# A change to a kernel

A Trainium2 kernel in raw Bass. Each change is traced through the code before it is run; then its result is given, and at the end why.

## The inputs

From the reference program:

~~~python
kernel_name = 'mk_adj_resnorm_d2_adj_r2_2b12ed'
_drawn_inputs = setup_inputs
def setup_inputs(seed: int=0):
    np.random.seed(seed)
    _w = jnp.asarray
    def _rec_inputs():
        import jax
        import jax.numpy as jnp
        _gk = jax.random.key(seed)
        x = -0.000929 + 1 * jax.random.normal(jax.random.fold_in(_gk, 1), (2048, 128), jnp.float32)
        _w = (1.0 + jnp.arange(2048, dtype=jnp.float32)) ** (-0.5)
        _w = _w / _w.mean()
        _pij = jnp.clip(0.000976562 * _w[:, None] * _w[None, :], 0.0, 1.0)
        _a = jax.random.uniform(jax.random.fold_in(_gk, 2), (2048, 2048)) < _pij
        _a = jnp.logical_or(_a, jnp.eye(2048, dtype=bool))
        _af = _a.astype(jnp.float32)
        _af = _af * jax.random.uniform(jax.random.fold_in(_gk, 3), (2048, 2048), jnp.float32, 0.05, 1)
        adj = _af
        return (x, adj)
    x, adj = _rec_inputs()
    def _L0_gnn_setup():
        import jax, jax.numpy as jnp
        import numpy as np
        N = 4096
        D = 128
        key = jax.random.key(seed)
        kx, ka, kw1, kw2 = jax.random.split(key, 4)
        x = jax.random.normal(kx, (N, D), dtype=jnp.float32)
        A = jax.random.uniform(ka, (N, N), dtype=jnp.float32)
        s = 0.05
        W1 = jax.random.normal(kw1, (D, D), dtype=jnp.float32) * s
        b1 = jnp.zeros((D,), dtype=jnp.float32)
        W2 = jax.random.normal(kw2, (D, D), dtype=jnp.float32) * s
        b2 = jnp.zeros((D,), dtype=jnp.float32)
        return {'x': x, 'A': A, 'W1': W1, 'b1': b1, 'W2': W2, 'b2': b2}
    _L0_gnn_all = _L0_gnn_setup()
    _L0_gnn_in = {k: v for k, v in _L0_gnn_all.items() if k in ('W1', 'b1', 'W2', 'b2')}
    del _L0_gnn_all
    def _L1_gnn_setup():
        import jax, jax.numpy as jnp
        import numpy as np
        N = 4096
        F_IN = 128
        FILTERS = 128
        EDGE_PROB = 0.004
        key = jax.random.key(seed)
        k_x, k_a, k_w1, k_w2, k_w3 = jax.random.split(key, 5)
        x = jax.random.normal(k_x, (N, F_IN), dtype=jnp.float32)
        A = (jax.random.uniform(k_a, (N, N)) < EDGE_PROB).astype(jnp.float32)
        scale = 1.0 / np.sqrt(F_IN)
        W1 = jax.random.normal(k_w1, (F_IN, FILTERS), dtype=jnp.float32) * scale
        W2 = jax.random.normal(k_w2, (F_IN, FILTERS), dtype=jnp.float32) * scale
        W3 = jax.random.normal(k_w3, (F_IN, FILTERS), dtype=jnp.float32) * scale
        return {'x': x, 'A': A, 'W1': W1, 'W2': W2, 'W3': W3}
    _L1_gnn_all = _L1_gnn_setup()
    _L1_gnn_in = {k: v for k, v in _L1_gnn_all.items() if k in ('W1', 'W2', 'W3')}
    del _L1_gnn_all
    return {'x': x, 'adj': adj, 'L0_gnn_W1': _L0_gnn_in['W1'], 'L0_gnn_b1': _L0_gnn_in['b1'], 'L0_gnn_W2': _L0_gnn_in['W2'], 'L0_gnn_b2': _L0_gnn_in['b2'], 'L1_gnn_W1': _L1_gnn_in['W1'], 'L1_gnn_W2': _L1_gnn_in['W2'], 'L1_gnn_W3': _L1_gnn_in['W3']}
def setup_inputs(seed=0):
    import zlib
    import numpy as np
    out = dict(_drawn_inputs(seed))
    spreads = {'L0_gnn_b1': (0.0, 0.1), 'L0_gnn_b2': (0.0, 0.1)}
    factors = {}
    for name, (base, spread) in spreads.items():
        noise = np.random.default_rng([zlib.crc32(name.encode()), seed]).standard_normal(out[name].shape)
        drawn = base * np.exp(spread * noise) if base else spread * noise
        out[name] = jnp.asarray(drawn.astype(out[name].dtype))
    for name, factor in factors.items():
        out[name] = (out[name] * factor).astype(out[name].dtype)
    return out
~~~

## The kernel

This version passes the check below.

~~~python
from contextlib import ExitStack
import concourse.bass as bass
from concourse import mybir
P = 128
N = 2048
D = 128
TILES = N // P
CHUNK = 512
CHUNKS = N // CHUNK
TPC = CHUNK // P
GROUPS = 4
STREAMED = TILES // GROUPS - 1
BLOCKS = GROUPS * STREAMED
RING = 4
HOPS = 5
NORMED = (1, 4)
HALVES = 2
EPS = 1e-5
WIDE = TILES
LIFTS = {2: 0, 3: 1}
X_GROUPS = ((0, 4), (4, 8), (8, 12), (12, 16))
X_SPLIT = (0, 0, 0, 3)
WARM = 12
IN_FLIGHT = 16
F32 = mybir.dt.float32
F32R = mybir.dt.float32r
ALU = mybir.AluOpType
ACT = mybir.ActivationFunctionType
W2, B1, B2 = 0, D, D + 1
V3 = B2 + 1
PARAMS = V3 + D
def streamed(k):
    return k % (STREAMED + 1) != STREAMED
ALL = range(TILES)
TURNS = {2: [(0, range(0, 8)), (1, range(0, 8)), (0, range(8, 12)), (1, range(8, 12)), (0, range(12, 16)),
             (1, range(12, 16)), (2, ALL), (3, ALL)]}
WIDE_AFTER = {(2, 0): 9, (2, 1): 11}
def tile_order(hop):
    return [(hop, c, k) for c, tiles in TURNS.get(hop, [(c, ALL) for c in range(CHUNKS)]) for k in tiles]
def first_of(hop, c):
    return next(k for _, chunk, k in tile_order(hop) if chunk == c)
def all_steps():
    order = [step for hop in range(HOPS) for step in tile_order(hop)]
    after = {order.index((hop, c, TILES - 1)) + WIDE_AFTER.get((hop, c), 5): (hop, c, WIDE)
             for hop in LIFTS for c in range(CHUNKS)}
    steps = []
    for at, step in enumerate(order):
        steps.append(step)
        if at in after:
            steps.append(after[at])
    return steps
STEPS = all_steps()
def end_of(hop, c):
    return STEPS.index((hop, c, TILES - 1)) + 1
def post_step(hop, c):
    return end_of(hop, c) + (8 if (hop, c) == (2, 1) else 4)
BEFORE = [0]
for _, _, _k in STEPS:
    BEFORE.append(BEFORE[-1] + streamed(_k))
ITEMS = BEFORE[-1]
CLOSE = {"stats": (1, 3), "moments": (2, 4), "shift": (4, 6), "apply": (5, 6, 7, 8), "high": 9, "low": 10}
WIDELY = {"stats": (2, 6), "moments": (4, 8), "shift": (6, 10), "apply": (7, 8, 11, 12), "high": 13, "low": 15}
OVERHANG = 12
LIFT_STEP = (1, 2, 0)
def evacuations(n):
    return [(hop, c) for hop in range(HOPS) for c in range(CHUNKS)
            if (hop, c) != (HOPS - 1, CHUNKS - 1) and BEFORE[end_of(hop, c)] + RING == n]
def norm_plan(hop, c):
    return CLOSE if hop == HOPS - 1 or c == CHUNKS - 1 else WIDELY
def norms(n, part, at=None):
    return [(hop, c) for later in range(OVERHANG + RING) for hop, c in posts(n, later) if hop in NORMED
            and later == (norm_plan(hop, c)[part] if at is None else norm_plan(hop, c)[part][at])]
def posts(n, later):
    return [(hop, c) for hop in range(HOPS) for c in range(CHUNKS)
            if (hop, c) != (HOPS - 1, CHUNKS - 1) and BEFORE[post_step(hop, c)] + RING + later == n]
def graph_layers(nc: bass.Bass, a_t, lead_in, x_rows, params, lifts, out_rows):
    with ExitStack() as ctx:
        place = [1152]
        def sb(name, shape, dt=F32):
            at = place[0]
            size = 4
            for n in shape[1:]:
                size *= n
            place[0] += (size + 31) // 32 * 32
            return nc.alloc_sbuf_tensor_at(name, shape, dt, offset=at)
        def psum(name, shape, dt=F32):
            return ctx.enter_context(nc.psum_tensor(name, shape, dt))
        def sem(name):
            return ctx.enter_context(nc.semaphore(name))
        adj = sb("adj", [P, CHUNKS, BLOCKS, CHUNK])
        lead_blocks = range(BLOCKS - 5, BLOCKS)
        lead = nc.alloc_sbuf_tensor_at("lead", [P, 1 + TILES, D], F32, offset=place[0] - len(lead_blocks) * CHUNK * 4)
        resident_high = sb("resident_high", [P, CHUNKS, GROUPS, CHUNK], F32R)
        resident_raw = nc.alloc_sbuf_tensor_at("resident_raw", [P, CHUNKS, GROUPS, CHUNK], F32, offset=place[0])
        resident_low = sb("resident_low", [P, CHUNKS, GROUPS, CHUNK], F32R)
        ring_high = sb("ring_high", [P, RING, CHUNK], F32R)
        ring_low = sb("ring_low", [P, RING, CHUNK], F32R)
        operand_high = sb("operand_high", [P, 2, TILES, D], F32R)
        operand_low = sb("operand_low", [P, 2, TILES, D], F32R)
        nodes = sb("nodes", [P, TILES, D])
        chunk_t = sb("chunk_t", [P, CHUNK])
        par = sb("par", [P, PARAMS])
        lift_high = sb("lift_high", [P, len(LIFTS), D], F32R)
        lift_raw = nc.alloc_sbuf_tensor_at("lift_raw", [P, len(LIFTS), D], F32, offset=place[0])
        lift_low = sb("lift_low", [P, len(LIFTS), D], F32R)
        ident = sb("ident", [P, P])
        stats = sb("stats", [P, TPC, 6])
        moments = sb("moments", [P, TPC, 2])
        variance = sb("variance", [P, TPC])
        exponent = sb("exponent", [P, TPC])
        rstd = sb("rstd", [P, TPC])
        shift = sb("shift", [P, TPC])
        filters = psum("filters", [P, CHUNKS, CHUNK])
        pair = psum("pair", [P, 2, CHUNK])
        turned = psum("turned", [P, TPC, D])
        weighted = psum("weighted", [P, TPC, D])
        adj_in = [[sem(f"adj_in{c}_{n}") for n in range(BLOCKS)] for c in range(CHUNKS)]
        resident_in = [[sem(f"resident_in{c}_{j}") for j in range(GROUPS)] for c in range(CHUNKS)]
        lead_sems = [sem(f"lead_in{g}") for g in range(len(X_GROUPS))]
        first_multiplied = sem("first_multiplied")
        x_in = sem("x_in")
        layer_0_in = sem("layer_0_in")
        lifts_in = sem("lifts_in")
        layer_1_in = sem("layer_1_in")
        warm_ready = sem("warm_ready")
        ident_zero = sem("ident_zero")
        ident_ready = sem("ident_ready")
        high_ready = sem("high_ready")
        low_ready = sem("low_ready")
        high_used = sem("high_used")
        low_used = sem("low_used")
        resident_high_ready = sem("resident_high_ready")
        resident_low_ready = sem("resident_low_ready")
        lift_high_ready = sem("lift_high_ready")
        lift_low_ready = sem("lift_low_ready")
        chunk_summed = sem("chunk_summed")
        chunk_evacuated = sem("chunk_evacuated")
        post_multiplied = sem("post_multiplied")
        operand_high_ready = sem("operand_high_ready")
        operand_low_ready = sem("operand_low_ready")
        residual_added = sem("residual_added")
        stats_ready = sem("stats_ready")
        moments_ready = sem("moments_ready")
        variance_ready = sem("variance_ready")
        exponent_ready = sem("exponent_ready")
        rstd_ready = sem("rstd_ready")
        shift_ready = sem("shift_ready")
        normalised = sem("normalised")
        last_normalised = sem("last_normalised")
        out_stored = sem("out_stored")
        block = ctx.enter_context(nc.Block())
        half_tiles = TPC // HALVES
        last_hop_groups = [slice(c * TPC, (c + 1) * TPC) for c in range(CHUNKS - 1)]
        last_hop_groups += [slice(t, t + half_tiles) for t in range(TILES - TPC, TILES, half_tiles)]
        last_banks = [weighted, turned]
        halves = [slice(h * half_tiles, (h + 1) * half_tiles) for h in range(HALVES)]
        whole_groups = len(NORMED) * CHUNKS - 1
        def sums_of(hop, c):
            if hop in (0, 1, 4):
                return filters[:, c, :]
            if hop == 2:
                return filters[:, 3, :] if c == 2 else pair[:, c % 3, :]
            return pair[:, (c + 1) % 2, :]
        def operands(hop, c):
            return len(X_GROUPS) + hop * CHUNKS + c + 1
        def residuals(hop, c):
            return NORMED.index(hop) * CHUNKS + c + 1
        def half_of(hop, c, half):
            return (residuals(hop, c) - 1) * HALVES + half
        def arrival(c, k):
            j, i = k // (STREAMED + 1), k % (STREAMED + 1)
            if i == STREAMED:
                return resident_in[c][j]
            return adj_in[c][j * STREAMED + i]
        def residents(c, k):
            order = tile_order(0)
            return sum(not streamed(tile) for _, _, tile in order[:order.index((0, c, k)) + 1])
        def product_of(g):
            if g < 2:
                return pair[:, g, :].rearrange("p (t d) -> p t d", d=D)
            return (turned if g == 2 else weighted)[:]
        @block.sync
        def _(sp):
            def load(c, k):
                j, i = k // (STREAMED + 1), k % (STREAMED + 1)
                if i == STREAMED:
                    sp.dma_start(resident_raw[:, c, j, :], a_t[c, :, k, :]).then_inc(arrival(c, k), 16)
                else:
                    sp.dma_start(adj[:, c, j * STREAMED + i, :], a_t[c, :, k, :]).then_inc(arrival(c, k), 16)
            for g in range(1, len(X_GROUPS)):
                part = slice(1 + X_GROUPS[g][0], 1 + X_GROUPS[g][1])
                sp.dma_start(lead[:, part, :], lead_in[:, part, :]).then_inc(lead_sems[g], 16)
            tiles = [(c, k) for hop, c, k in tile_order(0)]
            for n, (c, k) in enumerate(tiles):
                if n == 20:
                    sp.dma_start(par[:, W2:V3], params[:, W2:V3]).then_inc(layer_0_in, 16)
                if n >= IN_FLIGHT:
                    sp.wait_ge(arrival(*tiles[n - IN_FLIGHT]), 16)
                if c == CHUNKS - 1 and k // (STREAMED + 1) * STREAMED + k % (STREAMED + 1) == lead_blocks[0]:
                    sp.wait_ge(first_multiplied, len(X_GROUPS))
                load(c, k)
            sp.dma_start(nodes[:], x_rows[:]).then_inc(x_in, 16)
            sp.dma_start(lift_raw[:], lifts[:]).then_inc(lifts_in, 16)
            sp.dma_start(par[:, V3:], params[:, V3:]).then_inc(layer_1_in, 16)
            for n, tiles in enumerate(last_hop_groups):
                if n < CHUNKS - 1:
                    sp.wait_ge(normalised, (CHUNKS + n + 1) * TPC)
                else:
                    sp.wait_ge(last_normalised, n - CHUNKS + 2)
                sp.dma_start(out_rows[:, tiles, :], nodes[:, tiles, :]).then_inc(out_stored, 16)
            sp.wait_ge(out_stored, 16 * len(last_hop_groups))
        @block.gpsimd
        def _(pool):
            nc.gpsimd.memset(ident[:], 0.0).then_inc(ident_zero, 1)
            pool.wait_ge(ident_zero, 1)
            nc.gpsimd.affine_select(out=ident[:], in_=ident[:], compare_op=ALU.not_equal, fill=1.0, base=0,
                                    pattern=[[-1, P]], channel_multiplier=1).then_inc(ident_ready, 1)
            nc.gpsimd.memset(exponent[:], -0.5).then_inc(exponent_ready, 1)
            pool.wait_ge(exponent_ready, 1)
            for m in range((whole_groups + 1) * HALVES):
                n, half = m // HALVES, m % HALVES
                part = halves[half]
                if n:
                    pool.wait_ge(normalised, (n - 1) * TPC + (half + 1) * half_tiles)
                pool.wait_ge(variance_ready, m + 1)
                nc.gpsimd.tensor_tensor(rstd[:, part], variance[:, part], exponent[:, part], ALU.pow
                                        ).then_inc(rstd_ready, 1)
        @block.tensor
        def _(pe):
            def first_products(g):
                pe.wait_ge(lead_sems[g], 16)
                first, last = X_GROUPS[g]
                for t in range(first, last):
                    done = nc.tensor.matmul(product_of(g)[:, t - first, :], lead[:, 1 + t, :], lead[:, 0, :],
                                            start=True, stop=True)
                done.then_inc(first_multiplied, 1)
            def bank_free(hop, c):
                if hop == 0 and c == 0:
                    pe.wait_ge(operand_low_ready, len(X_GROUPS))
                elif hop in (0, 2, 3) and c > 0:
                    pe.wait_ge(operand_low_ready, operands(hop, c - 1))
                elif hop in NORMED and c > 0:
                    pe.wait_ge(residual_added, residuals(hop, c - 1))
                elif hop == 2:
                    pe.wait_ge(residual_added, CHUNKS)
            def post(hop, c):
                pe.wait_ge(chunk_evacuated, hop * CHUNKS + c + 1)
                if (hop, c) == (1, 0):
                    pe.wait_ge(ident_ready, 1)
                elif (hop, c) == (3, 0):
                    pe.wait_ge(layer_1_in, 16)
                elif (hop, c) == (0, 0):
                    pe.wait_ge(layer_0_in, 16)
                bank_free(hop, c)
                for t in range(TPC):
                    tile = chunk_t[:, t * P:(t + 1) * P]
                    if hop in (0, 3):
                        w = V3 if hop else W2
                        last = nc.tensor.matmul(weighted[:, t, :], tile, par[:, w:w + D], start=True, stop=True)
                    else:
                        last = nc.tensor.transpose(turned[:, t, :], tile, ident[:])
                last.then_inc(post_multiplied, 1)
            def tile_products(hop, c, k, n):
                j, i = k // (STREAMED + 1), k % (STREAMED + 1)
                if k == WIDE:
                    bank = filters[:, c, :]
                    y_high, y_low = lift_high[:, LIFTS[hop], :], lift_low[:, LIFTS[hop], :]
                    first, last = hop == 2, False
                    if (hop, c) == (2, 0):
                        pe.wait_ge(lift_low_ready, 1)
                else:
                    bank = sums_of(hop, c)
                    y_high, y_low = operand_high[:, hop % 2, k, :], operand_low[:, hop % 2, k, :]
                    first, last = k == first_of(hop, c) and hop != 4, k == TILES - 1
                if i < STREAMED:
                    a_high, a_low = ring_high[:, n % RING, :], ring_low[:, n % RING, :]
                    pe.wait_ge(high_ready, n + 1)
                else:
                    a_high, a_low = resident_high[:, c, j, :], resident_low[:, c, j, :]
                    if hop == 0:
                        pe.wait_ge(resident_high_ready, residents(c, k))
                nc.tensor.matmul(bank, y_low, a_high, start=first, stop=False)
                used = nc.tensor.matmul(bank, y_high, a_high, start=False, stop=False)
                if i < STREAMED:
                    used.then_inc(high_used, 1)
                    pe.wait_ge(low_ready, n + 1)
                elif hop == 0:
                    pe.wait_ge(resident_low_ready, residents(c, k))
                used = nc.tensor.matmul(bank, y_high, a_low, start=False, stop=last)
                if i < STREAMED:
                    used.then_inc(low_used, 1)
                if k == TILES - 1:
                    used.then_inc(chunk_summed, 1)
            def warm():
                nc.tensor.matmul(filters[:, 1, 0:P], chunk_t[:, 0:P], chunk_t[:, 0:P], start=True, stop=True)
            pe.wait_ge(warm_ready, 1)
            for _ in range(WARM):
                warm()
            for g in range(len(X_GROUPS)):
                first_products(g)
            n = 0
            known = [0] * HOPS
            for at, (hop, c, k) in enumerate(STEPS):
                for h in range(HOPS):
                    for chunk in range(CHUNKS):
                        if (h, chunk) != (HOPS - 1, CHUNKS - 1) and post_step(h, chunk) == at:
                            post(h, chunk)
                if hop == 0 and c == 0:
                    for g, (first, _) in enumerate(X_GROUPS):
                        if first == k:
                            pe.wait_ge(operand_low_ready, g + 1)
                elif k != WIDE and k // TPC >= known[hop]:
                    known[hop] = k // TPC + 1
                    pe.wait_ge(operand_low_ready, operands(hop - 1, k // TPC))
                tile_products(hop, c, k, n)
                n += streamed(k)
            pe.wait_ge(residual_added, residuals(HOPS - 1, CHUNKS - 2))
            for half in range(HALVES):
                bank = last_banks[half]
                tiles = last_hop_groups[CHUNKS - 1 + half]
                nc.tensor.matmul(bank[:, 0:half_tiles, :], ident[:], nodes[:, tiles, :], start=True, stop=False)
                pe.wait_ge(chunk_evacuated, HOPS * CHUNKS + half)
                for t in range(half_tiles):
                    k = half * half_tiles + t
                    last = nc.tensor.matmul(bank[:, t, :], chunk_t[:, k * P:(k + 1) * P], ident[:],
                                            start=False, stop=(t == half_tiles - 1))
                last.then_inc(post_multiplied, 1)
        @block.scalar
        def _(act):
            def evacuate(hop, c):
                act.wait_ge(chunk_summed, hop * CHUNKS + c + 1)
                if hop or c:
                    act.wait_ge(post_multiplied, hop * CHUNKS + c)
                if hop < 2:
                    if (hop, c) == (0, 0):
                        act.wait_ge(layer_0_in, 16)
                    b = B2 if hop else B1
                    nc.scalar.activation(chunk_t[:], sums_of(hop, c), ACT.Relu, bias=par[:, b:b + 1]
                                         ).then_inc(chunk_evacuated, 1)
                elif hop < 4:
                    nc.scalar.activation(chunk_t[:], sums_of(hop, c), ACT.Copy).then_inc(chunk_evacuated, 1)
                else:
                    nc.scalar.activation(chunk_t[:], sums_of(hop, c), ACT.Copy, scale=1.0 / 3.0
                                         ).then_inc(chunk_evacuated, 1)
            def operand_tiles(hop, c):
                part = slice(c * TPC, (c + 1) * TPC)
                if hop == 1:
                    act.wait_ge(normalised, (c + 1) * TPC)
                    source = nodes[:, part, :]
                else:
                    act.wait_ge(post_multiplied, hop * CHUNKS + c + 1)
                    source = turned[:] if hop == 2 else weighted[:]
                nc.scalar.activation(operand_high[:, (hop + 1) % 2, part, :], source, ACT.Copy
                                     ).then_inc(operand_high_ready, 1)
            def x_tiles(g):
                first, last = X_GROUPS[g]
                act.wait_ge(first_multiplied, g + 1)
                nc.scalar.activation(operand_high[:, 0, first:last, :], product_of(g), ACT.Copy
                                     ).then_inc(operand_high_ready, 1)
            def norm_apply(hop, c, t):
                tile = nodes[:, c * TPC + t, :]
                if t % half_tiles == 0:
                    act.wait_ge(shift_ready, half_of(hop, c, t // half_tiles) + 1)
                nc.scalar.activation(tile, tile, ACT.Identity, bias=shift[:, t:t + 1], scale=rstd[:, t:t + 1]
                                     ).then_inc(normalised, 1)
            def visits(n):
                for hop, c in evacuations(n):
                    evacuate(hop, c)
                for hop, c in posts(n, 0):
                    if hop in (0, 2, 3):
                        operand_tiles(hop, c)
                for t in range(TPC):
                    for hop, c in norms(n, "apply", t):
                        norm_apply(hop, c, t)
                for hop, c in norms(n, "high"):
                    if hop == 1:
                        operand_tiles(hop, c)
            first = slice(0, 1 + X_GROUPS[0][1])
            act.dma_start(lead[:, first, :], lead_in[:, first, :]).then_inc(lead_sems[0], 16)
            n = 0
            for at, (hop, c, k) in enumerate(STEPS):
                j, i = k // (STREAMED + 1), k % (STREAMED + 1)
                for g, step in enumerate(X_SPLIT):
                    if at == step:
                        x_tiles(g)
                if (hop, c, k) == LIFT_STEP:
                    act.wait_ge(lifts_in, 16)
                    nc.scalar.activation(lift_high[:], lift_raw[:], ACT.Copy).then_inc(lift_high_ready, 1)
                if i < STREAMED:
                    visits(n)
                    if n >= RING:
                        act.wait_ge(high_used, n - RING + 1)
                        act.wait_ge(low_ready, n - RING + 1)
                    if k == WIDE:
                        act.wait_ge(chunk_summed, hop * CHUNKS + c + 1)
                        source = sums_of(hop, c)
                    else:
                        if hop == 0:
                            act.wait_ge(arrival(c, k), 16)
                        source = adj[:, c, j * STREAMED + i, :]
                    nc.scalar.activation(ring_high[:, n % RING, :], source, ACT.Copy).then_inc(high_ready, 1)
                    n += 1
                elif hop == 0:
                    act.wait_ge(arrival(c, k), 16)
                    nc.scalar.activation(resident_high[:, c, j, :], resident_raw[:, c, j, :], ACT.Copy
                                         ).then_inc(resident_high_ready, 1)
            for n in range(ITEMS, ITEMS + OVERHANG):
                visits(n)
            act.wait_ge(chunk_summed, HOPS * CHUNKS)
            act.wait_ge(post_multiplied, HOPS * CHUNKS - 1)
            for half in range(HALVES):
                part = slice(half * half_tiles * P, (half + 1) * half_tiles * P)
                nc.scalar.activation(chunk_t[:, part], filters[:, CHUNKS - 1, part], ACT.Copy, scale=1.0 / 3.0
                                     ).then_inc(chunk_evacuated, 1)
        @block.vector
        def _(dve):
            def residual(hop, c):
                group = nodes[:, c * TPC:(c + 1) * TPC, :]
                dve.wait_ge(post_multiplied, hop * CHUNKS + c + 1)
                if (hop, c) == (1, 0):
                    dve.wait_ge(x_in, 16)
                elif (hop, c) == (4, 0):
                    dve.wait_ge(normalised, CHUNKS * TPC)
                nc.vector.tensor_tensor(group, turned[:], group, ALU.add).then_inc(residual_added, 1)
            def norm_stats(hop, c, half, rows):
                for t in range(half_tiles):
                    last = nc.vector.bn_stats(stats[:, half * half_tiles + t, :], rows[:, t, :])
                last.then_inc(stats_ready, 1)
            def norm_moments(hop, c, half):
                m = half_of(hop, c, half)
                part = halves[half]
                dve.wait_ge(stats_ready, m + 1)
                if m >= HALVES:
                    dve.wait_ge(shift_ready, m - HALVES + 1)
                for t in range(half_tiles):
                    t += half * half_tiles
                    last = nc.vector.bn_aggr(moments[:, t, :], stats[:, t, :])
                last.then_inc(moments_ready, 1)
                dve.wait_ge(moments_ready, m + 1)
                nc.vector.tensor_scalar(variance[:, part], moments[:, part, 1], EPS, None, ALU.add
                                        ).then_inc(variance_ready, 1)
            def norm_shift(hop, c, half):
                m = half_of(hop, c, half)
                part = halves[half]
                dve.wait_ge(rstd_ready, m + 1)
                if m >= HALVES:
                    dve.wait_ge(normalised, (m // HALVES - 1) * TPC + (half + 1) * half_tiles)
                nc.vector.scalar_tensor_tensor(shift[:, part], moments[:, part, 0], -1.0, rstd[:, part],
                                               ALU.mult, ALU.mult).then_inc(shift_ready, 1)
            def operand_tiles(hop, c):
                part = slice(c * TPC, (c + 1) * TPC)
                dve.wait_ge(operand_high_ready, operands(hop, c))
                high, low = operand_high[:, (hop + 1) % 2, part, :], operand_low[:, (hop + 1) % 2, part, :]
                source = {1: nodes[:, part, :], 2: turned[:]}.get(hop, weighted[:])
                nc.vector.tensor_tensor(low, source, high.bitcast(F32), ALU.subtract).then_inc(operand_low_ready, 1)
            def x_tiles(g):
                first, last = X_GROUPS[g]
                dve.wait_ge(operand_high_ready, g + 1)
                nc.vector.tensor_tensor(operand_low[:, 0, first:last, :], product_of(g),
                                        operand_high[:, 0, first:last, :].bitcast(F32), ALU.subtract
                                        ).then_inc(operand_low_ready, 1)
            def visits(n):
                for hop, c in posts(n, 0):
                    if hop in NORMED:
                        residual(hop, c)
                for hop, c in posts(n, 1):
                    if hop in (0, 2, 3):
                        operand_tiles(hop, c)
                for half in range(HALVES):
                    for hop, c in norms(n, "stats", half):
                        first = c * TPC + half * half_tiles
                        dve.wait_ge(residual_added, residuals(hop, c))
                        norm_stats(hop, c, half, nodes[:, first:first + half_tiles, :])
                    for hop, c in norms(n, "moments", half):
                        norm_moments(hop, c, half)
                    for hop, c in norms(n, "shift", half):
                        norm_shift(hop, c, half)
                for hop, c in norms(n, "low"):
                    if hop == 1:
                        operand_tiles(hop, c)
            nc.vector.memset(chunk_t[:, 0:P], 0.0).then_inc(warm_ready, 1)
            n = 0
            for at, (hop, c, k) in enumerate(STEPS):
                j, i = k // (STREAMED + 1), k % (STREAMED + 1)
                for g, step in enumerate(X_SPLIT):
                    if at == step:
                        x_tiles(g)
                if (hop, c, k) == LIFT_STEP:
                    dve.wait_ge(lift_high_ready, 1)
                    nc.vector.tensor_tensor(lift_low[:], lift_raw[:], lift_high[:].bitcast(F32), ALU.subtract
                                            ).then_inc(lift_low_ready, 1)
                if i < STREAMED:
                    visits(n)
                    if n >= RING:
                        dve.wait_ge(low_used, n - RING + 1)
                    dve.wait_ge(high_ready, n + 1)
                    source = sums_of(hop, c) if k == WIDE else adj[:, c, j * STREAMED + i, :]
                    nc.vector.tensor_tensor(ring_low[:, n % RING, :], source, ring_high[:, n % RING, :].bitcast(F32),
                                            ALU.subtract).then_inc(low_ready, 1)
                    n += 1
                elif hop == 0:
                    dve.wait_ge(resident_high_ready, residents(c, k))
                    nc.vector.tensor_tensor(resident_low[:, c, j, :], resident_raw[:, c, j, :],
                                            resident_high[:, c, j, :].bitcast(F32), ALU.subtract
                                            ).then_inc(resident_low_ready, 1)
            for n in range(ITEMS, ITEMS + OVERHANG):
                visits(n)
            hop, c = HOPS - 1, CHUNKS - 1
            for half in range(HALVES):
                dve.wait_ge(post_multiplied, HOPS * CHUNKS + half)
                norm_stats(hop, c, half, last_banks[half])
                norm_moments(hop, c, half)
            for half in range(HALVES):
                first = c * TPC + half * half_tiles
                dve.wait_ge(rstd_ready, half_of(hop, c, half) + 1)
                for t in range(half_tiles):
                    at = half * half_tiles + t
                    last = nc.vector.tensor_scalar(nodes[:, first + t, :], last_banks[half][:, t, :],
                                                   moments[:, at, 0:1], rstd[:, at:at + 1], ALU.subtract, ALU.mult)
                last.then_inc(last_normalised, 1)
def kernel(x, adj, L0_gnn_W1, L0_gnn_b1, L0_gnn_W2, L0_gnn_b2, L1_gnn_W1, L1_gnn_W2, L1_gnn_W3):
    import numpy as np
    import concourse.bacc as bacc
    from concourse.bass_utils import run_bass_kernel_spmd
    x, adj = np.asarray(x), np.asarray(adj)
    arrays = {
        "a_t": adj.reshape(CHUNKS, CHUNK, TILES, P).transpose(0, 3, 2, 1),
        "lead_in": np.concatenate([np.asarray(L0_gnn_W1)[:, None, :], x.T.reshape(D, TILES, P)], axis=1),
        "x_rows": x.reshape(TILES, P, D).transpose(1, 0, 2),
        "params": np.concatenate([np.asarray(L0_gnn_W2), np.asarray(L0_gnn_b1)[:, None],
                                  np.asarray(L0_gnn_b2)[:, None], np.asarray(L1_gnn_W3)], axis=1),
        "lifts": np.stack([np.asarray(L1_gnn_W1), np.asarray(L1_gnn_W2)], axis=1),
    }
    arrays = {name: np.ascontiguousarray(a) for name, a in arrays.items()}
    nc = bacc.Bacc("TRN2", target_bir_lowering=False, num_devices=1, dynamic_dma_scratch_size=1024)
    ins = [nc.dram_tensor(name, a.shape, F32, kind="ExternalInput").ap() for name, a in arrays.items()]
    out_rows = nc.dram_tensor("out_rows", (P, TILES, D), F32, kind="ExternalOutput").ap()
    graph_layers(nc, *ins, out_rows)
    r = run_bass_kernel_spmd(nc, [arrays], core_ids=[0])
    return np.asarray(r.results[0]["out_rows"]).transpose(1, 0, 2).reshape(N, D)
~~~

## The check

Each version is built for the chip and then run in the instruction-level simulator with its race detector on. The run must end, and the outputs must be finite and agree with the reference within bounds. A version can fail by a data race, a semaphore race, a deadlock, NaN or inf, wrong values, a read of memory that it has not written, or a refusal by the build. The simulator fills memory that was never written with NaN and refuses most reads of bytes that still belong to an earlier tile.

## Change 1, to the kernel above

~~~diff
--- before.py
+++ after.py
@@ -19,8 +19,9 @@
 WIDE = TILES
 LIFTS = {2: 0, 3: 1}
 X_GROUPS = ((0, 4), (4, 8), (8, 12), (12, 16))
-X_SPLIT = (0, 0, 0, 3)
-WARM = 12
+X_SPLIT = (0, 0, 1, 3)
+LEAD = 2
+WARM = 7
 IN_FLIGHT = 16
 F32 = mybir.dt.float32
 F32R = mybir.dt.float32r
@@ -60,6 +61,7 @@
 ITEMS = BEFORE[-1]
 CLOSE = {"stats": (1, 3), "moments": (2, 4), "shift": (4, 6), "apply": (5, 6, 7, 8), "high": 9, "low": 10}
 WIDELY = {"stats": (2, 6), "moments": (4, 8), "shift": (6, 10), "apply": (7, 8, 11, 12), "high": 13, "low": 15}
+PIECES = (slice(0, 2), slice(2, 3), slice(3, 4))
 OVERHANG = 12
 LIFT_STEP = (1, 2, 0)
 def evacuations(n):
@@ -116,6 +118,7 @@
         weighted = psum("weighted", [P, TPC, D])
         adj_in = [[sem(f"adj_in{c}_{n}") for n in range(BLOCKS)] for c in range(CHUNKS)]
         resident_in = [[sem(f"resident_in{c}_{j}") for j in range(GROUPS)] for c in range(CHUNKS)]
+        lead_first = sem("lead_first")
         lead_sems = [sem(f"lead_in{g}") for g in range(len(X_GROUPS))]
         first_multiplied = sem("first_multiplied")
         x_in = sem("x_in")
@@ -150,9 +153,6 @@
         out_stored = sem("out_stored")
         block = ctx.enter_context(nc.Block())
         half_tiles = TPC // HALVES
-        last_hop_groups = [slice(c * TPC, (c + 1) * TPC) for c in range(CHUNKS - 1)]
-        last_hop_groups += [slice(t, t + half_tiles) for t in range(TILES - TPC, TILES, half_tiles)]
-        last_banks = [weighted, turned]
         halves = [slice(h * half_tiles, (h + 1) * half_tiles) for h in range(HALVES)]
         whole_groups = len(NORMED) * CHUNKS - 1
         def sums_of(hop, c):
@@ -165,6 +165,8 @@
             return len(X_GROUPS) + hop * CHUNKS + c + 1
         def residuals(hop, c):
             return NORMED.index(hop) * CHUNKS + c + 1
+        def last_tiles(piece):
+            return slice(TILES - TPC + PIECES[piece].start, TILES - TPC + PIECES[piece].stop)
         def half_of(hop, c, half):
             return (residuals(hop, c) - 1) * HALVES + half
         def arrival(c, k):
@@ -187,8 +189,8 @@
                     sp.dma_start(resident_raw[:, c, j, :], a_t[c, :, k, :]).then_inc(arrival(c, k), 16)
                 else:
                     sp.dma_start(adj[:, c, j * STREAMED + i, :], a_t[c, :, k, :]).then_inc(arrival(c, k), 16)
-            for g in range(1, len(X_GROUPS)):
-                part = slice(1 + X_GROUPS[g][0], 1 + X_GROUPS[g][1])
+            for g, (first, last) in enumerate(X_GROUPS):
+                part = slice(1 + (first or LEAD), 1 + last)
                 sp.dma_start(lead[:, part, :], lead_in[:, part, :]).then_inc(lead_sems[g], 16)
             tiles = [(c, k) for hop, c, k in tile_order(0)]
             for n, (c, k) in enumerate(tiles):
@@ -202,13 +204,15 @@
             sp.dma_start(nodes[:], x_rows[:]).then_inc(x_in, 16)
             sp.dma_start(lift_raw[:], lifts[:]).then_inc(lifts_in, 16)
             sp.dma_start(par[:, V3:], params[:, V3:]).then_inc(layer_1_in, 16)
-            for n, tiles in enumerate(last_hop_groups):
-                if n < CHUNKS - 1:
-                    sp.wait_ge(normalised, (CHUNKS + n + 1) * TPC)
-                else:
-                    sp.wait_ge(last_normalised, n - CHUNKS + 2)
+            for c in range(CHUNKS - 1):
+                tiles = slice(c * TPC, (c + 1) * TPC)
+                sp.wait_ge(normalised, (CHUNKS + c + 1) * TPC)
                 sp.dma_start(out_rows[:, tiles, :], nodes[:, tiles, :]).then_inc(out_stored, 16)
-            sp.wait_ge(out_stored, 16 * len(last_hop_groups))
+            for piece in range(1, len(PIECES)):
+                tiles = last_tiles(piece)
+                sp.wait_ge(last_normalised, piece)
+                sp.dma_start(out_rows[:, tiles, :], nodes[:, tiles, :]).then_inc(out_stored, 16)
+            sp.wait_ge(out_stored, 16 * (CHUNKS - 1 + len(PIECES)))
         @block.gpsimd
         def _(pool):
             nc.gpsimd.memset(ident[:], 0.0).then_inc(ident_zero, 1)
@@ -217,7 +221,7 @@
                                     pattern=[[-1, P]], channel_multiplier=1).then_inc(ident_ready, 1)
             nc.gpsimd.memset(exponent[:], -0.5).then_inc(exponent_ready, 1)
             pool.wait_ge(exponent_ready, 1)
-            for m in range((whole_groups + 1) * HALVES):
+            for m in range(whole_groups * HALVES):
                 n, half = m // HALVES, m % HALVES
                 part = halves[half]
                 if n:
@@ -225,12 +229,20 @@
                 pool.wait_ge(variance_ready, m + 1)
                 nc.gpsimd.tensor_tensor(rstd[:, part], variance[:, part], exponent[:, part], ALU.pow
                                         ).then_inc(rstd_ready, 1)
+            pool.wait_ge(normalised, whole_groups * TPC)
+            for piece, part in enumerate(PIECES):
+                pool.wait_ge(variance_ready, whole_groups * HALVES + piece + 1)
+                nc.gpsimd.tensor_tensor(rstd[:, part], variance[:, part], exponent[:, part], ALU.pow
+                                        ).then_inc(rstd_ready, 1)
         @block.tensor
         def _(pe):
             def first_products(g):
-                pe.wait_ge(lead_sems[g], 16)
                 first, last = X_GROUPS[g]
                 for t in range(first, last):
+                    if t == 0:
+                        pe.wait_ge(lead_first, 16)
+                    if t == (first or LEAD):
+                        pe.wait_ge(lead_sems[g], 16)
                     done = nc.tensor.matmul(product_of(g)[:, t - first, :], lead[:, 1 + t, :], lead[:, 0, :],
                                             start=True, stop=True)
                 done.then_inc(first_multiplied, 1)
@@ -315,15 +327,17 @@
                 tile_products(hop, c, k, n)
                 n += streamed(k)
             pe.wait_ge(residual_added, residuals(HOPS - 1, CHUNKS - 2))
-            for half in range(HALVES):
-                bank = last_banks[half]
-                tiles = last_hop_groups[CHUNKS - 1 + half]
-                nc.tensor.matmul(bank[:, 0:half_tiles, :], ident[:], nodes[:, tiles, :], start=True, stop=False)
+            for half, bank in enumerate((weighted, turned)):
+                first = TILES - TPC + half * half_tiles
+                nc.tensor.matmul(bank[:, 0:half_tiles, :], ident[:], nodes[:, first:first + half_tiles, :], start=True,
+                                 stop=False)
+            for piece, part in enumerate(PIECES):
+                half = part.start // half_tiles
+                bank = (weighted, turned)[half]
                 pe.wait_ge(chunk_evacuated, HOPS * CHUNKS + half)
-                for t in range(half_tiles):
-                    k = half * half_tiles + t
-                    last = nc.tensor.matmul(bank[:, t, :], chunk_t[:, k * P:(k + 1) * P], ident[:],
-                                            start=False, stop=(t == half_tiles - 1))
+                for t in range(part.start, part.stop):
+                    last = nc.tensor.matmul(bank[:, t % half_tiles, :], chunk_t[:, t * P:(t + 1) * P], ident[:],
+                                            start=False, stop=t % half_tiles == half_tiles - 1)
                 last.then_inc(post_multiplied, 1)
         @block.scalar
         def _(act):
@@ -375,8 +389,8 @@
                 for hop, c in norms(n, "high"):
                     if hop == 1:
                         operand_tiles(hop, c)
-            first = slice(0, 1 + X_GROUPS[0][1])
-            act.dma_start(lead[:, first, :], lead_in[:, first, :]).then_inc(lead_sems[0], 16)
+            first = slice(0, 1 + LEAD)
+            act.dma_start(lead[:, first, :], lead_in[:, first, :]).then_inc(lead_first, 16)
             n = 0
             for at, (hop, c, k) in enumerate(STEPS):
                 j, i = k // (STREAMED + 1), k % (STREAMED + 1)
@@ -412,6 +426,13 @@
                 part = slice(half * half_tiles * P, (half + 1) * half_tiles * P)
                 nc.scalar.activation(chunk_t[:, part], filters[:, CHUNKS - 1, part], ACT.Copy, scale=1.0 / 3.0
                                      ).then_inc(chunk_evacuated, 1)
+            act.wait_ge(shift_ready, whole_groups * HALVES + 1)
+            for t in range(half_tiles):
+                nc.scalar.activation(nodes[:, TILES - TPC + t, :], weighted[:, t, :], ACT.Identity, bias=shift[:, t:t + 1],
+                                     scale=rstd[:, t:t + 1]).then_inc(normalised, 1)
+            tiles = last_tiles(0)
+            act.wait_ge(normalised, whole_groups * TPC + half_tiles)
+            act.dma_start(out_rows[:, tiles, :], nodes[:, tiles, :]).then_inc(out_stored, 16)
         @block.vector
         def _(dve):
             def residual(hop, c):
@@ -505,19 +526,28 @@
                                             ).then_inc(resident_low_ready, 1)
             for n in range(ITEMS, ITEMS + OVERHANG):
                 visits(n)
-            hop, c = HOPS - 1, CHUNKS - 1
-            for half in range(HALVES):
-                dve.wait_ge(post_multiplied, HOPS * CHUNKS + half)
-                norm_stats(hop, c, half, last_banks[half])
-                norm_moments(hop, c, half)
-            for half in range(HALVES):
-                first = c * TPC + half * half_tiles
-                dve.wait_ge(rstd_ready, half_of(hop, c, half) + 1)
-                for t in range(half_tiles):
-                    at = half * half_tiles + t
-                    last = nc.vector.tensor_scalar(nodes[:, first + t, :], last_banks[half][:, t, :],
-                                                   moments[:, at, 0:1], rstd[:, at:at + 1], ALU.subtract, ALU.mult)
-                last.then_inc(last_normalised, 1)
+            done = HOPS * CHUNKS - 1
+            for piece, part in enumerate(PIECES):
+                m = whole_groups * HALVES + piece
+                dve.wait_ge(post_multiplied, done + piece + 1)
+                for t in range(part.start, part.stop):
+                    bank = turned if piece else weighted
+                    last = nc.vector.bn_stats(stats[:, t, :], bank[:, t % half_tiles, :])
+                last.then_inc(stats_ready, 1)
+                dve.wait_ge(shift_ready, whole_groups * HALVES)
+                dve.wait_ge(stats_ready, m + 1)
+                for t in range(part.start, part.stop):
+                    last = nc.vector.bn_aggr(moments[:, t, :], stats[:, t, :])
+                last.then_inc(moments_ready, 1)
+                dve.wait_ge(moments_ready, m + 1)
+                nc.vector.tensor_scalar(variance[:, part], moments[:, part, 1], EPS, None, ALU.add
+                                        ).then_inc(variance_ready, 1)
+            norm_shift(HOPS - 1, CHUNKS - 1, 0)
+            for piece in range(1, len(PIECES)):
+                t = PIECES[piece].start
+                dve.wait_ge(rstd_ready, whole_groups * HALVES + piece + 1)
+                nc.vector.tensor_scalar(nodes[:, TILES - TPC + t, :], turned[:, t - half_tiles, :], moments[:, t, 0:1],
+                                        rstd[:, t:t + 1], ALU.subtract, ALU.mult).then_inc(last_normalised, 1)
 def kernel(x, adj, L0_gnn_W1, L0_gnn_b1, L0_gnn_W2, L0_gnn_b2, L1_gnn_W1, L1_gnn_W2, L1_gnn_W3):
     import numpy as np
     import concourse.bacc as bacc
~~~

### Trace

1. The diff, hunk by hunk.
- Constants: `X_SPLIT` becomes (0, 0, 1, 3), `LEAD = 2`, `WARM = 7`, and `PIECES` = tiles 0-1, 2, 3 of the last group.
- New semaphore `lead_first`; `last_hop_groups` and `last_banks` go; `last_tiles` is added.
- sync: lead loads for all four groups; the last store loop is split into three chunk stores and pieces 1 and 2, with a new total on `out_stored`.
- gpsimd: 14 half-group `pow` operations, then one per piece.
- tensor: `first_products` waits per part; at the tail both identity matmuls come first, then three pieces into banks `weighted` and `turned`.
- scalar: shorter lead load; a tail apply from `weighted` into `nodes`; a store from the ACT queue.
- vector: the tail runs by piece, then one `norm_shift` and two `tensor_scalar`.

2. Lead coverage. ACT loads slots 0:3 (W1, tiles 0 and 1) on `lead_first`. SP with g=0 loads `slice(1 + (first or LEAD), 1 + last)` = 3:5, and with g=1 loads 5:9; the last group is 13:17. All 17 slots are written once. PE waits for `lead_first` at t=0, for `lead_sems[0]` at t=2, then at t=4, 8 and 12. Slot 0 was waited for at t=0. The overlay on `adj` blocks 7..11 of chunk 3 is still loaded only after `first_multiplied` reaches 4, and those products have consumed every lead DMA. This closes.

3. Can `X_SPLIT` starve PE? Group 2 is now copied at step 1, after ring item 0, on both ACT and DVE. PE needs `operand_low_ready` 1 at k=0 and 3 at k=8. ACT's first `high_used` wait is at n=4, later than step 3, so groups 2 and 3 are out before any ring backpressure. The group order stays 0, 1, 2, 3, so the counts name the right groups. The first post into `weighted` is at step 20 behind `operand_low_ready` 4. Fewer `warm()` calls leave no count dependent on them.

4. Counters at the tail. `whole_groups` is 7, so `stats_ready`, `moments_ready`, `variance_ready`, `rstd_ready` and `shift_ready` stand at 14, and `normalised` at 28. Pieces take the first four to 15, 16, 17. Pool waits for `variance_ready` 15, 16, 17; DVE waits for `rstd_ready` 15 in `norm_shift` (m = 14), then 16 and 17. `post_multiplied` is 19 after the posts, and DVE waits for 20, 21, 22. `chunk_evacuated` is waited for at 20, 21, 21 against 19 + 2 increments. All match.

5. Is there a cycle? DVE runs all three pieces before `norm_shift`; these need only PE, and PE needs only ACT's two evacuations. Pool's wait for `normalised` 28 is met by the `norm_apply` of (4,2), which ACT issues before its tail. ACT's wait for `shift_ready` 15 needs `norm_shift`, which needs `rstd_ready` 15 and `normalised` 26. No cycle.

6. Reuse of the small tiles. Could Pool overwrite `rstd` under ACT? The wait for `normalised` 28 covers every apply. Could DVE overwrite `variance` or `moments` too soon? `dve.wait_ge(shift_ready, whole_groups * HALVES)` comes before `bn_aggr`, and each shift waited for its `rstd_ready`. `stats` is rewritten before that wait, but its last readers were waited for through `moments_ready` 14. `shift[:, 0:2]` is rewritten after `normalised` 26, the first two tiles of group (4,2). Closed.

7. Writes to `nodes` 12..15. The identity matmuls read them before any piece, and the chain to the writers passes through `post_multiplied` and DVE, so the write follows the read. ACT waits for its own `normalised` 30 before its DMA. The `out_stored` total is 3 + 2 + 1 = 6 stores, 96, equal to `16 * (CHUNKS - 1 + len(PIECES))`. Two queues add to it, but the only wait is for the full sum. `normalised` is incremented by ACT alone.

8. Values. The identity matmul with start sets the bits of columns 0:256 in each bank, and the later transposing matmuls add onto them. `turned[:, t - half_tiles]` gives 0 and 1 for t = 2 and 3. ACT computes rstd·x − mean·rstd, the same value as before. ACT may read PSUM with [P,1] scale and bias, and Pool touches SBUF only.

9. PSUM banks at the tail. `turned` is [P, 4, 128] fp32, 2 KiB per partition, one bank. Piece 1 writes `turned[:, 0, :]` and increments `post_multiplied` to 21. Piece 2 then waits for `chunk_evacuated` 21, already met, and writes `turned[:, 1, :]` at once. DVE waits only for `post_multiplied` 21 and runs `bn_stats` on `turned[:, 0, :]`. What orders that read against piece 2's write? Nothing: PE waits for no DVE signal, and DVE waits for 22 only in the next piece. The bytes differ, but bank and quadrants are the same. The Trainium skill's PSUM page says two engines in one bank and quadrant at once collide even at disjoint columns, and asks for guarding by bank. The removed tail gave each half its own bank and had no such pair.

10. Does timing hide it? DVE first does piece 0's `bn_stats`, `bn_aggr` and variance operations, roughly a microsecond, while PE needs a few hundred nanoseconds per fp32 product, so piece 2 has probably ended before the read starts. A check by actual overlap would then stay quiet; one by ordering would report it. The read also falls inside a group whose stop comes with piece 2; the PSUM page says that hardware allows a synchronised read of a partial sum.

11. The remaining tail pair: ACT reads `weighted` while DVE reads `turned`, in different banks, with PE finished. DVE's piece 0 read of `weighted` is ordered before ACT's by `shift_ready` 15.

12. Weighing. Lead loads, counters, reuse, values and stores all close. The single open place is the pair of piece 2's PE write and piece 1's DVE read in the bank of `turned`, with no semaphore between them. It is a possible fault rather than certain in time, but unordered on the printed lines. The forecast is a bank conflict reported as a race, with a pass nearly as likely since the accesses probably do not meet in time.

Verdict before the run: it fails with a data race (chance of passing: 45 in 100).

### Result

The version failed with a data race.

~~~text
PsumBankConflict: PSUM bank conflict (core 0): DVE READ(turned) and the earlier PE WRITE(turned) both use PSUM bank 6, partitions 0-31, and nothing orders them: the earlier instruction is PE instruction #1089 and engine DVE is only synchronized with PE instructions through #1088.
Prior Instruction I-1953 :  PE Matmult wait:S[chunk_evacuated]>=21 out=[dt.float32@turned_set+128:[[512, 128], [1, 128]]] in=[dt.float32@ident_64_set:[[128, 128], [1, 128]], dt.float32@chunk_t_59_set+384:[[512, 128], [1, 128]]] start_tensor_calc=False stop_tensor_calc=True tile_size=(128, 128) tile_position=(0, 0)  update:S[post_multiplied]++1
Current Instruction I-3938 : DVE BNStats wait:S[post_multiplied]>=21 out=[dt.float32@stats_65_set+12:[[24, 128], [1, 6]]] in=[dt.float32@turned_set:[[512, 128], [1, 128]]]  update:S[stats_ready]++1
~~~

## Trying a fix

Step 9 found it: PE #1089 is piece 2's product into `turned+128`, the DVE `BNStats` is piece 1's read, and its wait for 21 covers only #1088. Both use bank 6. The read must wait for `post_multiplied` 22; bytes, banks and pieces can stay.

~~~diff
--- before.py
+++ after.py
@@ -530,5 +530,5 @@
             for piece, part in enumerate(PIECES):
                 m = whole_groups * HALVES + piece
-                dve.wait_ge(post_multiplied, done + piece + 1)
+                dve.wait_ge(post_multiplied, done + (len(PIECES) if piece else 1))
                 for t in range(part.start, part.stop):
                     bank = turned if piece else weighted
~~~

The DVE waits become 20, 22 and 22, so both reads of `turned` follow its last PE write, while piece 0 reads `weighted` as before. PE's tail waits only for ACT's evacuations, so the later wait closes no cycle, and `post_multiplied` does reach 22. Increments and store totals are untouched. ACT's later read of `weighted` has its own bank. What remains is a second fault that this report hid. Chance of passing: 91 in 100.

The patched version passed the check.

The run confirms that DVE's wait for 22 cures the bank conflict in the simulator; the patched version was not run on a chip. It gives up the overlap of piece 1's statistics with piece 2's product; a bank of its own for piece 2 would keep it. The forecast's "PE's tail waits only for ACT's evacuations" is false: PE also waits for `residual_added` 7, which DVE raises before its tail.

## Why change 1 failed

The deciding rule, from the Trainium skill's PSUM page, is to order two engines by bank and quadrant, not by address. A run on a chip can be harmed too: that page gives a `PSUM_COLLISION` error and wrong reads if the two overlap in time; whether they would here is not run. Before the change, one half per bank protected the tail.

The trace in hindsight. The forecast was right, and step 9 decided it.

Step 5 is false in "PE needs only ACT's two evacuations". PE also waits for `residual_added` at `residuals(HOPS - 1, CHUNKS - 2)`, which is 4 + 2 + 1 = 7; DVE raises it in `visits` before its tail, so there is still no cycle.

Step 8's "the same value as before" holds in algebra only. The removed tail computed (x − mean)·rstd on DVE, so the rounding of tiles 12 and 13 may differ.

Step 10 rested its durations on a guess. The result settles its doubt about the checker: the report is by ordering. The trace named no second fault, and the patched version showed none in the check.

To carry over. When a tail is cut into finer pieces, look for pieces that share a PSUM bank and quadrant and are read by another engine under separate semaphore counts. The later piece's matmul must then be ordered with the read of the earlier one, even at other columns; here the read's wait for the later matmul does that, and pieces in different banks or quadrants need none.
